# A change to a kernel

A Trainium2 kernel in Tile for eight cores. Each change is traced through the code before it is run; then its result is given, and at the end why.

## The inputs

From the reference program:

~~~python
kernel_name = 'mk_flamingo_gated_d1_seqx_r2_db0393'
~~~

The reference program's inputs, by name, type and shape, before any split over the cores:

~~~text
x: bfloat16 [16, 256, 512]
ctx_1024: bfloat16 [16, 256, 512]
g_xattn: bfloat16 [1]
g_ffn: bfloat16 [1]
L0_xattn_igate_w: bfloat16 [8, 1536]
L0_xattn_igate_b: bfloat16 [8]
L0_xattn_fgate_w: bfloat16 [8, 1536]
L0_xattn_fgate_b: bfloat16 [8]
L0_xattn_ln_scale: bfloat16 [512]
L0_ffn_router_w: bfloat16 [16, 512]
L0_ffn_expert_gate: bfloat16 [16, 512, 256]
L0_ffn_expert_up: bfloat16 [16, 512, 256]
L0_ffn_expert_down: bfloat16 [16, 256, 512]
L0_ffn_shared_gate: bfloat16 [512, 512]
L0_ffn_shared_up: bfloat16 [512, 512]
L0_ffn_shared_down: bfloat16 [512, 512]
~~~

## The kernel

This version passes the check below.

~~~python
from concourse import mybir
import concourse.bass as bass
from concourse.libnrt import PhysicalAddress, get_dma_mask_from_physical, logical_to_physical_core_id
F32 = mybir.dt.float32
F32R = mybir.dt.float32r
BF = mybir.dt.bfloat16
U32 = mybir.dt.uint32
ALU = mybir.AluOpType
ACTF = mybir.ActivationFunctionType
P = 128
D = 512
NH = 8
DH = 64
E = 16
CAP = 64
SL = E * CAP
def input_shard_spec():
    c = ("core_a", "core_b", "hbm")
    return {"x": (c, None, None), "ctx_1024": (c, None, None)}
def kernel(tc, ins, outs):
    nc = tc.nc
    V, S, G, T, SP = nc.vector, nc.scalar, nc.gpsimd, nc.tensor, nc.sync
    out = outs[0]
    ins = {k: v[tuple(slice(None) for _ in v.shape)] for k, v in ins.items()}
    from contextlib import ExitStack
    with ExitStack() as st:
        cp = st.enter_context(tc.sbuf_pool(name="const", bufs=1))
        wp = st.enter_context(tc.sbuf_pool(name="wts", bufs=1))
        pp = st.enter_context(tc.sbuf_pool(name="pers", bufs=1))
        k2 = st.enter_context(tc.sbuf_pool(name="work2", bufs=2))
        wr = st.enter_context(tc.sbuf_pool(name="wrot", bufs=5))
        t3 = st.enter_context(tc.sbuf_pool(name="t3", bufs=8))
        dmp = st.enter_context(tc.sbuf_pool(name="dmp", bufs=11))
        k3 = st.enter_context(tc.sbuf_pool(name="work3", bufs=4))
        k1 = st.enter_context(tc.sbuf_pool(name="work1", bufs=1))
        k4 = st.enter_context(tc.sbuf_pool(name="work4", bufs=4))
        psA = st.enter_context(tc.psum_pool(name="psA", bufs=6))
        psO = st.enter_context(tc.psum_pool(name="psO", bufs=1))
        blk = tc.block(schedule_with_timeline_sim=True)
        blk.__enter__()
        S.preload_act_table_set("natural_log_exp_and_others")
        def bank(dt=F32):
            n = 512 if dt != BF else 1024
            return psA.tile([P, n], dt, name="bk", tag="bk")
        xs = [pp.tile([P, 2, D], BF, name=f"x{b}") for b in range(2)]
        cs_ = [pp.tile([P, 2, D], BF, name=f"c{b}") for b in range(2)]
        graw = k4.tile([16, 3 * D], BF, name="graw", tag="graw", bufs=1)
        rraw = k4.tile([16, D], BF, name="rraw", tag="rraw", bufs=1)
        gbias = cp.tile([P, 16], BF, name="gbias")
        gg = cp.tile([P, 2], BF, name="gg")
        lnsc = k4.tile([P, D], BF, name="lnsc", tag="lnsc", bufs=1)
        def ldx(q, b, i):
            q.dma_start(out=xs[b][:, i, :], in_=ins["x"][b, i * P:(i + 1) * P, :])
        ldx(SP, 0, 0)
        S.dma_start(out=cs_[0][:], in_=ins["ctx_1024"][0].rearrange("(n p) d -> p n d", p=P))
        ldx(SP, 0, 1)
        S.dma_start(out=graw[0:8, :], in_=ins["L0_xattn_igate_w"])
        SP.dma_start(out=graw[8:16, :], in_=ins["L0_xattn_fgate_w"])
        SP.dma_start(out=xs[1][:], in_=ins["x"][1].rearrange("(n p) d -> p n d", p=P))
        SP.dma_start(out=cs_[1][:], in_=ins["ctx_1024"][1].rearrange("(n p) d -> p n d", p=P))
        SP.dma_start(out=gbias[:, 0:8], in_=ins["L0_xattn_igate_b"].unsqueeze(0).broadcast_to([P, 8]))
        SP.dma_start(out=gbias[:, 8:16], in_=ins["L0_xattn_fgate_b"].unsqueeze(0).broadcast_to([P, 8]))
        SP.dma_start(out=rraw[:], in_=ins["L0_ffn_router_w"])
        SP.dma_start(out=lnsc[:], in_=ins["L0_xattn_ln_scale"].unsqueeze(0).broadcast_to([P, D]))
        SP.dma_start(out=gg[:, 0:1], in_=ins["g_xattn"].unsqueeze(0).broadcast_to([P, 1]))
        SP.dma_start(out=gg[:, 1:2], in_=ins["g_ffn"].unsqueeze(0).broadcast_to([P, 1]))
        wsg = wp.tile([P, 4, D], BF, name="wsg")
        wsu = wp.tile([P, 4, D], BF, name="wsu")
        wsd = wp.tile([P, 4, D], BF, name="wsd")
        SP.dma_start(out=wsg[:], in_=ins["L0_ffn_shared_gate"].rearrange("(k p) i -> p k i", p=P))
        SP.dma_start(out=wsu[:], in_=ins["L0_ffn_shared_up"].rearrange("(k p) i -> p k i", p=P))
        def load_pair(pr):
            e = pr * 2
            tg = wr.tile([P, 2, 4, 256], BF, name="weg", tag="weg")
            tu = wr.tile([P, 2, 4, 256], BF, name="weu", tag="weu")
            td = wr.tile([P, 2, 2, D], BF, name="wed", tag="wed")
            SP.dma_start(out=tg[:], in_=ins["L0_ffn_expert_gate"][e:e + 2].rearrange("e (k p) i -> p e k i", p=P))
            SP.dma_start(out=tu[:], in_=ins["L0_ffn_expert_up"][e:e + 2].rearrange("e (k p) i -> p e k i", p=P))
            SP.dma_start(out=td[:], in_=ins["L0_ffn_expert_down"][e:e + 2].rearrange("e (k p) i -> p e k i", p=P))
            return tg, tu, td
        wpair = {pr: load_pair(pr) for pr in range(5)}
        SP.dma_start(out=wsd[:], in_=ins["L0_ffn_shared_down"].rearrange("(k p) i -> p k i", p=P))
        onesf = cp.tile([P, P], F32, name="onesf")
        V.memset(onesf[:], 1.0)
        idf = cp.tile([P, P], F32, name="idf")
        G.affine_select(out=idf[:], in_=onesf[:], pattern=[[1, P]], compare_op=ALU.is_equal, fill=0.0, base=0, channel_multiplier=-1)
        idb = cp.tile([P, P], BF, name="idb")
        V.tensor_copy(out=idb[:], in_=idf[:])
        mhalf = cp.tile([P, 2], F32, name="mhalf")
        V.memset(mhalf[:], -0.5)
        epsc = cp.tile([P, 2], F32, name="epsc")
        V.memset(epsc[:, 0:1], 1e-5)
        V.memset(epsc[:, 1:2], -2.0794415416798357)
        pm1 = cp.tile([P, NH, 2], F32, name="pm1")
        V.memset(pm1[:], -1.0)
        V.memset(pm1[:, :, 0:1], 1.0)
        onesb = cp.tile([P, P], BF, name="onesb")
        V.memset(onesb[:], 1.0)
        mneg = cp.tile([P, P], BF, name="mneg")
        V.memset(mneg[:], 0.0)
        zer = cp.tile([96, 256], F32, name="zer")
        V.memset(zer[:], 0.0)
        trif = cp.tile([P, P], F32, name="trif")
        G.affine_select(out=trif[:], in_=onesf[:], pattern=[[1, P]], compare_op=ALU.is_ge, fill=0.0, base=0, channel_multiplier=-1)
        sel8 = cp.tile([96, NH], F32, name="sel8")
        V.tensor_tensor(out=sel8[:], in0=idf[0:96, 0:8], in1=idf[0:96, 32:40], op=ALU.add)
        V.tensor_tensor(out=sel8[:], in0=sel8[:], in1=idf[0:96, 64:72], op=ALU.add)
        sel = cp.tile([96, NH, P], BF, name="sel")
        S.mul(out=sel[:], in_=sel8[:].unsqueeze(2).broadcast_to([96, NH, P]), mul=-1.0)
        aps = [pp.tile([P, 2, 3, 32], F32, name=f"ap{b}") for b in range(2)]
        for b in range(2):
            V.memset(aps[b][:], 0.0)
        G.affine_select(out=mneg[:], in_=mneg[:], pattern=[[1, P]], compare_op=ALU.is_ge, fill=-1e30, base=0, channel_multiplier=-1)
        trib = cp.tile([P, P], BF, name="trib")
        io16 = cp.tile([P, E], F32, name="io16")
        iot = cp.tile([P, CAP, E], BF, name="iot")
        wT = cp.tile([P, 12, 16], BF, name="wT")
        pw = bank(BF)
        for c in range(12):
            T.transpose(pw[:, c * 16:c * 16 + 16], graw[:, c * P:(c + 1) * P], idb[0:16, 0:16])
        V.tensor_scalar(out=wT[:, 0:4].rearrange("p a b -> p (a b)"), in0=pw[:, 0:64], scalar1=8.0, scalar2=None, op0=ALU.mult)
        V.tensor_copy(out=wT[:, 4:12].rearrange("p a b -> p (a b)"), in_=pw[:, 64:192])
        wrT = cp.tile([P, 4, 16], BF, name="wrT")
        tg2 = cp.tile([P, 2], F32, name="tg2")
        scx = cp.tile([P, D], F32, name="scx")
        def late_consts():
            G.affine_select(out=trib[:], in_=onesb[:], pattern=[[1, P]], compare_op=ALU.is_ge, fill=0.0, base=-1, channel_multiplier=-1)
            G.iota(iot[:], pattern=[[1, CAP], [0, E]], base=1, channel_multiplier=0, allow_small_or_imprecise_dtypes=True)
            G.iota(io16[:], pattern=[[1, E]], base=0, channel_multiplier=0, allow_small_or_imprecise_dtypes=True)
            pw = bank(BF)
            for c in range(4):
                T.transpose(pw[:, c * 16:c * 16 + 16], rraw[:, c * P:(c + 1) * P], idb[0:16, 0:16])
            V.tensor_copy(out=wrT[:].rearrange("p a b -> p (a b)"), in_=pw[:, 0:64])
            S.activation(out=tg2[:], in_=gg[:], func=ACTF.Exp, scale=2.0)
            V.tensor_scalar_add(out=tg2[:], in0=tg2[:], scalar1=1.0)
            V.reciprocal(out=tg2[:], in_=tg2[:])
            V.tensor_scalar(out=tg2[:], in0=tg2[:], scalar1=-2.0, scalar2=1.0, op0=ALU.mult, op1=ALU.add)
            V.tensor_scalar(out=scx[:], in0=lnsc[:], scalar1=tg2[:, 0:1], scalar2=None, op0=ALU.mult)
        def rstd2(mv, act, sixteen=False):
            rs = k4.tile([P, 2], F32, name="rs", tag="rs")
            if act:
                S.activation(out=rs[:], in_=mv[:, :, 1], func=ACTF.Ln, bias=epsc[:, 0:1])
                S.activation(out=rs[:], in_=rs[:], func=ACTF.Exp, scale=-0.5, bias=epsc[:, 1:2] if sixteen else 0.0)
            else:
                V.tensor_scalar(out=rs[:], in0=mv[:, :, 1], scalar1=1e-5, scalar2=None, op0=ALU.add)
                G.tensor_tensor(out=rs[:], in0=rs[:], in1=mhalf[:], op=ALU.pow)
            return rs
        def stats(srcs):
            mv = k4.tile([P, 2, 2], F32, name="mv", tag="mv")
            for i, s in enumerate(srcs):
                stt = k4.tile([P, 6], F32, name="bst", tag="bst")
                V.bn_stats(out=stt[:], in_=s)
                V.bn_aggr(out=mv[:, i, :], in_=stt[:])
            return mv
        st_ = [dict() for _ in range(2)]
        def stage1(b):
            d = st_[b]
            qh = t3.tile([P, 4, 256], BF, name="qh", tag="t3")
            ql = t3.tile([P, 4, 256], BF, name="ql", tag="t3")
            kT = t3.tile([P, 4, 256], BF, name="kT", tag="t3")
            va = pp.tile([P, 2, NH, 66], F32R, name=f"va{b}")
            gt = pp.tile([P, 2, 16], F32, name=f"gt{b}")
            d.update(qh=qh, ql=ql, kT=kT, va=va, gt=gt)
            mv = stats([xs[b][:, i, :] for i in range(2)])
            rs = rstd2(mv, True, True)
            for i in range(2):
                tsl = slice(i * P, (i + 1) * P)
                pk = bank(BF)
                for c in range(4):
                    T.transpose(pk[:, c * P:(c + 1) * P], cs_[b][:, i, c * P:(c + 1) * P], idb[:])
                S.copy(out=kT[:, :, tsl], in_=pk[:, 0:512].rearrange("p (c t) -> p c t", c=4))
            yield
            for i in range(2):
                tsl = slice(i * P, (i + 1) * P)
                q32 = k4.tile([P, D], F32, name="q32", tag="w512")
                V.tensor_scalar(out=q32[:], in0=xs[b][:, i, :], scalar1=mv[:, i, 0:1], scalar2=rs[:, i:i + 1], op0=ALU.subtract, op1=ALU.mult)
                pt = bank()
                for c in range(4):
                    T.transpose(pt[:, c * P:(c + 1) * P], q32[:, c * P:(c + 1) * P], idf[:])
                S.copy(out=qh[:, :, tsl], in_=pt[:].rearrange("p (c t) -> p c t", c=4))
                V.tensor_tensor(out=ql[:, :, tsl], in0=pt[:].rearrange("p (c t) -> p c t", c=4), in1=qh[:, :, tsl], op=ALU.subtract)
                yield
            pg = bank()
            for i in range(2):
                tsl = slice(i * P, (i + 1) * P)
                n = 0
                for (l, w0) in ((kT, 4), (kT, 8), (qh, 0), (ql, 0)):
                    for c in range(4):
                        T.matmul(pg[:, i * 16:i * 16 + 16], lhsT=l[:, c, tsl], rhs=wT[:, w0 + c, :], start=(n == 0), stop=(n == 15))
                        n += 1
            V.tensor_tensor(out=gt[:], in0=pg[:, 0:32].rearrange("p (i g) -> p i g", i=2), in1=gbias[:].unsqueeze(1).broadcast_to([P, 2, 16]), op=ALU.add)
            for i in range(2):
                G.tensor_copy(out=va[:, i, :, 0:64], in_=cs_[b][:, i, :].rearrange("p (h d) -> p h d", h=NH))
                G.tensor_copy(out=va[:, i, :, 64:66], in_=pm1[:])
            yield
        def stage2(b):
            d = st_[b]
            gt = d["gt"]
            f = gt[:, :, 8:16]
            ab = k2.tile([P, 2, 8], F32, name="ab", tag="ab")
            S.activation(out=ab[:], in_=f, func=ACTF.Abs)
            S.activation(out=ab[:], in_=ab[:], func=ACTF.Exp, scale=-1.0)
            S.activation(out=ab[:], in_=ab[:], func=ACTF.Ln, bias=1.0)
            lf = k2.tile([P, 2, 8], F32, name="lf", tag="lf")
            V.scalar_tensor_tensor(out=lf[:], in0=f, scalar=0.0, in1=ab[:], op0=ALU.min, op1=ALU.subtract)
            yield
            pc = bank()
            T.matmul(pc[:, 0:8], lhsT=trif[:], rhs=lf[:, 0, :], start=True, stop=True)
            T.matmul(pc[:, 8:16], lhsT=onesf[:], rhs=lf[:, 0, :], start=True, stop=False)
            T.matmul(pc[:, 8:16], lhsT=trif[:], rhs=lf[:, 1, :], start=False, stop=True)
            csb = k2.tile([P, 2, 8], F32, name="csb", tag="csb")
            ap = aps[b]
            for i in range(2):
                V.tensor_tensor(out=ap[:, i, :, 0:8], in0=gt[:, i, 0:8].unsqueeze(1).broadcast_to([P, 3, 8]),
                                in1=pc[:, i * 8:i * 8 + 8].unsqueeze(1).broadcast_to([P, 3, 8]), op=ALU.subtract)
            pa = bank()
            for i in range(2):
                T.transpose(pa[0:96, i * P:(i + 1) * P], ap[:, i].rearrange("p g h -> p (g h)"), idf[:])
            V.tensor_copy(out=csb[:], in_=pc[:, 0:16].rearrange("p (i h) -> p i h", i=2))
            yield
            M = k1.tile([96, 256], F32, name="M", tag="M")
            V.tensor_tensor_scan(out=M[:], data0=zer[:], data1=pa[0:96, 0:256], initial=-3e38, op0=ALU.add, op1=ALU.max)
            Ms = pp.tile([96, 256], BF, name=f"Ms{b}")
            r1 = k1.tile([96, 256], F32, name="r1", tag="r1")
            hb = k1.tile([96, 256], BF, name="hb", tag="hb")
            hb2 = k1.tile([96, 256], BF, name="hb2", tag="hb2")
            V.tensor_copy(out=hb[:], in_=M[:])
            S.copy(out=Ms[0:32], in_=M[0:32])
            V.tensor_tensor(out=r1[:], in0=M[:], in1=hb[:], op=ALU.subtract)
            S.copy(out=Ms[32:64], in_=r1[32:64])
            V.tensor_copy(out=hb2[64:96], in_=r1[64:96])
            V.tensor_tensor(out=Ms[64:96], in0=r1[64:96], in1=hb2[64:96], op=ALU.subtract)
            d.update(Ms=Ms, ap=ap, Dm=[None] * NH)
            yield
            pm = bank()
            for i in range(2):
                T.transpose(pm[:, i * 8:i * 8 + 8], M[0:8, i * P:(i + 1) * P], idf[0:8, 0:8])
            emx = pp.tile([P, 2, 8], F32, name=f"emx{b}")
            V.tensor_tensor(out=csb[:], in0=csb[:], in1=pm[:, 0:16].rearrange("p (i h) -> p i h", i=2), op=ALU.add)
            S.activation(out=emx[:], in_=csb[:], func=ACTF.Exp, scale=-1.0)
            V.tensor_scalar_add(out=emx[:], in0=emx[:], scalar1=1e-6)
            d.update(emx=emx)
            yield
        def dmat(b, h):
            d = st_[b]
            Ms, ap = d["Ms"], d["ap"]
            Dh = dmp.tile([P, 384], F32, name="Dm", tag="Dm")
            pb = bank()
            T.matmul(pb[:, 0:256], lhsT=sel[:, h, :], rhs=Ms[:, 0:256], start=True, stop=False)
            T.matmul(pb[:, 256:384], lhsT=sel[:, h, :], rhs=Ms[:, 128:256], start=False, stop=False)
            T.matmul(pb[:, 0:128], lhsT=idb[:], rhs=mneg[:], start=False, stop=False)
            T.matmul(pb[:, 256:384], lhsT=idb[:], rhs=mneg[:], start=False, stop=True)
            S.activation(out=Dh[:, 0:256], in_=pb[:, 0:256], func=ACTF.Exp, bias=ap[:, 0, 0, h:h + 1])
            S.activation(out=Dh[:, 256:384], in_=pb[:, 256:384], func=ACTF.Exp, bias=ap[:, 1, 0, h:h + 1])
            d["Dm"][h] = Dh
        def dmats(b):
            for h in range(NH):
                dmat(b, h)
                yield
        def stage3(b, early=False):
            d = st_[b]
            qh, ql, kT, va, emx = (d[k] for k in ("qh", "ql", "kT", "va", "emx"))
            hn = [k4.tile([P, NH, DH], F32, name="hn", tag="w512") for i in range(2)]
            bst = [k4.tile([P, 2, 6], F32, name="bsth", tag="bsth") for i in range(2)]
            for g in range(2):
                o = psO.tile([P, 2, 512], F32, name="po", tag="po")
                for pr in range(2):
                    hs = [g * 4 + pr * 2, g * 4 + pr * 2 + 1]
                    c = hs[0] // 2
                    sc = [bank(), bank()]
                    for (q, fl) in ((qh, 0), (ql, 1)):
                        for s, p0 in ((sc[0], 0), (sc[1], 64)):
                            ps = slice(p0, p0 + 64)
                            T.matmul(s[:, 0:256], lhsT=kT[ps, c, 0:128], rhs=q[ps, c, :], start=(fl == 0), stop=(fl == 1))
                    for (q, fl) in ((qh, 0), (ql, 1)):
                        for s, p0 in ((sc[0], 0), (sc[1], 64)):
                            ps = slice(p0, p0 + 64)
                            T.matmul(s[:, 256:384], lhsT=kT[ps, c, 128:256], rhs=q[ps, c, 128:256], start=(fl == 0), stop=(fl == 1))
                    if not early:
                        dmat(b, hs[0])
                        dmat(b, hs[1])
                    for j, h in enumerate(hs):
                        C = k3.tile([P, 384], F32R, name="C", tag="C")
                        V.tensor_tensor(out=C[:], in0=sc[j][:, 0:384], in1=d["Dm"][h][:], op=ALU.mult)
                        os = slice((h % 4) * 66, (h % 4) * 66 + 66)
                        T.matmul(o[:, 0, os], lhsT=C[:, 0:128], rhs=va[:, 0, h, :], start=True, stop=True)
                        T.matmul(o[:, 1, os], lhsT=C[:, 128:256], rhs=va[:, 0, h, :], start=True, stop=False)
                        T.matmul(o[:, 1, os], lhsT=C[:, 256:384], rhs=va[:, 1, h, :], start=False, stop=True)
                        yield
                ov = o[:, :, 0:264].rearrange("p i (h d) -> p i h d", h=4)
                den = k4.tile([P, 2, 4], F32, name="den", tag="den")
                V.scalar_tensor_tensor(out=den[:], in0=ov[:, :, :, 64], scalar=1e-6, in1=emx[:, :, g * 4:g * 4 + 4], op0=ALU.add, op1=ALU.max)
                V.scalar_tensor_tensor(out=den[:], in0=ov[:, :, :, 65], scalar=1e-6, in1=den[:], op0=ALU.add, op1=ALU.max)
                V.reciprocal(out=den[:], in_=den[:])
                for i in range(2):
                    V.tensor_tensor(out=hn[i][:, g * 4:g * 4 + 4, :], in0=ov[:, i, :, 0:64], in1=den[:, i].unsqueeze(2).broadcast_to([P, 4, 64]), op=ALU.mult)
                for i in range(2):
                    V.bn_stats(out=bst[i][:, g, :], in_=hn[i][:, g * 4:g * 4 + 4, :].rearrange("p h d -> p (h d)"))
                yield
            d["x1"] = [pp.tile([P, D], F32, name=f"x1{b}{i}") for i in range(2)]
            hf = [hn[i][:].rearrange("p h d -> p (h d)") for i in range(2)]
            mv = k4.tile([P, 2, 2], F32, name="mv", tag="mv")
            for i in range(2):
                V.bn_aggr(out=mv[:, i, :], in_=bst[i][:])
            rs = rstd2(mv, b == 0)
            for i in range(2):
                V.scalar_tensor_tensor(out=hf[i], in0=hf[i], scalar=mv[:, i, 0:1], in1=scx[:], op0=ALU.subtract, op1=ALU.mult)
            yield
            for i in range(2):
                V.scalar_tensor_tensor(out=d["x1"][i][:], in0=hf[i], scalar=rs[:, i:i + 1], in1=xs[b][:, i, :], op0=ALU.mult, op1=ALU.add)
            yield
        def stage4(b):
            d = st_[b]
            xh = t3.tile([P, 4, 256], BF, name="xh", tag="t3")
            xl = t3.tile([P, 4, 256], BF, name="xl", tag="t3")
            xnb = [pp.tile([P, D], BF, name=f"xnb{b}{i}") for i in range(2)]
            Pm = [k2.tile([P, CAP, E], BF, name="Pm", tag="Pm") for i in range(2)]
            Pw = [k2.tile([P, E, CAP], BF, name="Pw", tag="Pw") for i in range(2)]
            d.update(xh=xh, xnb=xnb, Pm=Pm, Pw=Pw)
            mv = stats([d["x1"][i][:] for i in range(2)])
            rs = rstd2(mv, b == 0)
            yield
            for i in range(2):
                tsl = slice(i * P, (i + 1) * P)
                xn = k4.tile([P, D], F32, name="xn", tag="w512")
                V.tensor_scalar(out=xn[:], in0=d["x1"][i][:], scalar1=mv[:, i, 0:1], scalar2=rs[:, i:i + 1], op0=ALU.subtract, op1=ALU.mult)
                G.tensor_copy(out=xnb[i][:], in_=xn[:])
                pt = bank()
                for c in range(4):
                    T.transpose(pt[:, c * P:(c + 1) * P], xn[:, c * P:(c + 1) * P], idf[:])
                S.copy(out=xh[:, :, tsl], in_=pt[:].rearrange("p (c t) -> p c t", c=4))
                V.tensor_tensor(out=xl[:, :, tsl], in0=pt[:].rearrange("p (c t) -> p c t", c=4), in1=xh[:, :, tsl], op=ALU.subtract)
                yield
            pl = bank()
            for i in range(2):
                tsl = slice(i * P, (i + 1) * P)
                n = 0
                for l in (xh, xl):
                    for c in range(4):
                        T.matmul(pl[:, i * 16:i * 16 + 16], lhsT=l[:, c, tsl], rhs=wrT[:, c, :], start=(n == 0), stop=(n == 7))
                        n += 1
            lg = k2.tile([P, 2, E], F32, name="lg", tag="lg")
            V.tensor_copy(out=lg[:], in_=pl[:, 0:32].rearrange("p (i e) -> p i e", i=2))
            mx = k2.tile([P, 2, 8], F32, name="mx", tag="mx")
            ix = k2.tile([P, 2, 8], U32, name="ix", tag="ix")
            for i in range(2):
                V.max_with_indices(out_max=mx[:, i], out_indices=ix[:, i], in_=lg[:, i])
            ixf = k2.tile([P, 2, 2], F32, name="ixf", tag="ixf")
            V.tensor_copy(out=ixf[:], in_=ix[:, :, 0:2])
            oh = k2.tile([P, 2, 2, E], BF, name="oh", tag="oh")
            V.tensor_tensor(out=oh[:].rearrange("p i k e -> p (i k) e"), in0=io16[:].unsqueeze(1).broadcast_to([P, 4, E]),
                            in1=ixf[:].rearrange("p i k -> p (i k)").unsqueeze(2).broadcast_to([P, 4, E]), op=ALU.is_equal)
            Mk = k2.tile([P, 2, E], BF, name="Mk", tag="Mk")
            V.tensor_tensor(out=Mk[:], in0=oh[:, :, 0], in1=oh[:, :, 1], op=ALU.add)
            pr = bank()
            T.matmul(pr[:, 0:16], lhsT=trib[:], rhs=Mk[:, 0, :], start=True, stop=True)
            T.matmul(pr[:, 16:32], lhsT=onesb[:], rhs=Mk[:, 0, :], start=True, stop=False)
            T.matmul(pr[:, 16:32], lhsT=trib[:], rhs=Mk[:, 1, :], start=False, stop=True)
            df = k2.tile([P, 2], F32, name="df", tag="df")
            V.tensor_tensor(out=df[:], in0=mx[:, :, 0], in1=mx[:, :, 1], op=ALU.subtract)
            S.activation(out=df[:], in_=df[:], func=ACTF.Tanh, scale=0.5)
            pos = k2.tile([P, 2, E], BF, name="pos", tag="pos")
            V.scalar_tensor_tensor(out=pos[:], in0=pr[:, 0:32].rearrange("p (i e) -> p i e", i=2), scalar=1.0, in1=Mk[:], op0=ALU.add, op1=ALU.mult)
            for i in range(2):
                V.tensor_tensor(out=Pm[i][:], in0=iot[:],
                                in1=pos[:, i].unsqueeze(1).broadcast_to([P, CAP, E]), op=ALU.is_equal)
            yield
            w1 = k2.tile([P, 2, 2], F32, name="w1", tag="w1")
            V.tensor_scalar(out=w1[:, :, 0], in0=df[:], scalar1=0.5, scalar2=0.5, op0=ALU.mult, op1=ALU.add)
            V.tensor_scalar(out=w1[:, :, 1], in0=df[:], scalar1=-0.5, scalar2=0.5, op0=ALU.mult, op1=ALU.add)
            wo = k2.tile([P, 2, 2, E], F32, name="wo", tag="wo")
            V.tensor_tensor(out=wo[:].rearrange("p i k e -> p (i k) e"), in0=oh[:].rearrange("p i k e -> p (i k) e"),
                            in1=w1[:].rearrange("p i k -> p (i k)").unsqueeze(2).broadcast_to([P, 4, E]), op=ALU.mult)
            wg = k2.tile([P, 2, E], BF, name="wg", tag="wg")
            V.tensor_tensor(out=wg[:], in0=wo[:, :, 0], in1=wo[:, :, 1], op=ALU.add)
            for i in range(2):
                G.tensor_tensor(out=Pw[i][:].rearrange("p e s -> p s e"), in0=Pm[i][:], in1=wg[:, i].unsqueeze(1).broadcast_to([P, CAP, E]), op=ALU.mult)
            yield
        def shared_up(b):
            d = st_[b]
            xh = d["xh"]
            ash = t3.tile([P, 4, 256], BF, name="ash", tag="t3")
            d["ash"] = ash
            for c0 in range(0, 4):
                gu = bank()
                for j, w in enumerate((wsg, wsu)):
                    for k in range(4):
                        T.matmul(gu[:, j * 256:(j + 1) * 256], lhsT=w[:, k, c0 * P:(c0 + 1) * P], rhs=xh[:, k, :], start=(k == 0), stop=(k == 3))
                sg = k4.tile([P, 256], BF, name="sg", tag="sg")
                S.activation(out=sg[:], in_=gu[:, 0:256], func=ACTF.Silu)
                V.tensor_tensor(out=ash[:, c0, :], in0=sg[:], in1=gu[:, 256:512], op=ALU.mult)
                yield
        def stage5(b, mine, order, evac):
            d = st_[b]
            xnb, Pm, Pw, ash = (d[k] for k in ("xnb", "Pm", "Pw", "ash"))
            xg = pp.tile([P, 4, SL], BF, name="xg", tag="xg")
            n = 0
            for s in range(2):
                for c in range(4):
                    pd = bank()
                    for i in range(2):
                        T.matmul(pd[:].rearrange("p (e s) -> p e s", e=8), lhsT=xnb[i][:, c * P:(c + 1) * P], rhs=Pm[i][:].rearrange("p s e -> p e s")[:, s * 8:(s + 1) * 8, :], start=(i == 0), stop=(i == 1))
                    evac(n)(out=xg[:, c, s * 512:(s + 1) * 512], in_=pd[:])
                    n += 1
                    yield
            Gt = pp.tile([P, 2, 8, P], BF, name="Gt", tag="Gt")
            y = pp.tile([P, 8, D], BF, name="y", tag="y")
            def gate_up(pr):
                tgw, tuw, tdw = wpair[pr]
                gu = bank()
                for j, w in enumerate((tgw, tuw)):
                    for e2 in range(2):
                        e = pr * 2 + e2
                        for c in range(2):
                            o0 = j * 256 + e2 * 128 + c * 64
                            for k in range(4):
                                T.matmul(gu[:, o0:o0 + 64], lhsT=w[:, e2, k, c * P:(c + 1) * P], rhs=xg[:, k, e * CAP:(e + 1) * CAP], start=(k == 0), stop=(k == 3))
                sg = k4.tile([P, 256], BF, name="sg", tag="sg")
                S.activation(out=sg[:], in_=gu[:, 0:256], func=ACTF.Silu)
                aT = k4.tile([P, 2, 2, 64], BF, name="aT", tag="aT")
                V.tensor_tensor(out=aT[:].rearrange("p a b c -> p (a b c)"), in0=sg[:], in1=gu[:, 256:512], op=ALU.mult)
                return aT
            def down(pr, aT, n):
                tdw = wpair[pr][2]
                py = bank()
                for c in range(2):
                    for e2 in range(2):
                        T.matmul(py[e2 * 64:(e2 + 1) * 64, :], lhsT=aT[:, e2, c, :], rhs=tdw[:, e2, c, :], start=(c == 0), stop=(c == 1))
                evac(n)(out=y[:, pr, :], in_=py[:])
            groups = [order[i:i + 2] for i in range(0, 8, 2)]
            prev = None
            for gi, gr in enumerate(groups):
                cur = []
                for pr in gr:
                    cur.append((pr, gate_up(pr)))
                    yield
                if gi == 1:
                    for i in range(2):
                        pg = bank(BF)
                        for c in range(8):
                            T.transpose(pg[:, c * P:(c + 1) * P], Pw[i][:].rearrange("p e s -> p (e s)")[:, c * P:(c + 1) * P], idb[:])
                        (S.copy if i else V.tensor_copy)(out=Gt[:, i].rearrange("p c t -> p (c t)"), in_=pg[:])
                        yield
                for n, (pr, aT) in enumerate(prev or []):
                    down(pr, aT, n)
                    yield
                prev = cur
            for n, (pr, aT) in enumerate(prev):
                down(pr, aT, n)
                yield
            for i in range(2):
                o = bank()
                for c in range(4):
                    T.matmul(o[:], lhsT=ash[:, c, i * P:(i + 1) * P], rhs=wsd[:, c, :], start=(c == 0), stop=False)
                for n, c in enumerate(order):
                    T.matmul(o[:], lhsT=Gt[:, i, c, :], rhs=y[:, c, :], start=False, stop=(n == 7))
                V.scalar_tensor_tensor(out=mine[:, i, :], in0=o[:], scalar=tg2[:, 1:2], in1=d["x1"][i][:], op0=ALU.mult, op1=ALU.add)
                yield
        def chain(*gs):
            for g in gs:
                yield from g
        def run(*gs):
            for g in gs:
                for _ in g:
                    pass
        def weave(a, na, b, nb):
            a, b = iter(a), iter(b)
            la = lb = True
            while la or lb:
                for _ in range(na):
                    if la:
                        la = next(a, a) is not a
                for _ in range(nb):
                    if lb:
                        lb = next(b, b) is not b
        mines = [pp.tile([P, 2, D], BF, name=f"mine{b}") for b in range(2)]
        alt = lambda n: (V.tensor_copy if n % 2 else S.copy)
        onA = lambda n: S.copy
        def lz(f, *a):
            yield from f(*a)
        def late():
            late_consts()
            yield
        run(stage1(0))
        weave(stage2(0), 1, lz(stage1, 1), 1)
        weave(stage3(0), 2, chain(late(), lz(stage2, 1)), 1)
        weave(stage4(0), 1, lz(dmats, 1), 2)
        def loads(prs):
            t = {}
            for pr in prs:
                e = pr * 2
                tg = wr.tile([P, 2, 4, 256], BF, name="weg", tag="weg")
                tu = wr.tile([P, 2, 4, 256], BF, name="weu", tag="weu")
                SP.dma_start(out=tg[:], in_=ins["L0_ffn_expert_gate"][e:e + 2].rearrange("e (k p) i -> p e k i", p=P))
                SP.dma_start(out=tu[:], in_=ins["L0_ffn_expert_up"][e:e + 2].rearrange("e (k p) i -> p e k i", p=P))
                t[pr] = (tg, tu)
            for pr in prs:
                e = pr * 2
                td = wr.tile([P, 2, 2, D], BF, name="wed", tag="wed")
                SP.dma_start(out=td[:], in_=ins["L0_ffn_expert_down"][e:e + 2].rearrange("e (k p) i -> p e k i", p=P))
                wpair[pr] = t[pr] + (td,)
        def weave2(a, b, counts):
            b = iter(b)
            for j, _ in enumerate(a):
                for _ in range(counts[j] if j < len(counts) else counts[-1]):
                    next(b, None)
            for _ in b:
                pass
        loads((5, 6, 7))
        weave2(chain(lz(stage3, 1, True), lz(stage4, 1)), chain(lz(shared_up, 0), lz(stage5, 0, mines[0], list(range(8)), onA)), [1] * 10 + [2, 3, 4, 3, 3, 4])
        loads((0, 1, 2))
        run(shared_up(1), stage5(1, mines[1], [3, 4, 5, 6, 7, 0, 1, 2], alt))
        blk.__exit__(None, None, None)
        ev = nc.dram_tensor("evbuf", [2, 8, P, 2 * D], BF, kind="Internal")
        phys = lambda l, nd: PhysicalAddress.from_phys(logical_to_physical_core_id(l, nd, trn_type="TRN2"))
        with tc.collective(replica_groups=[list(range(8))], shared_outs=[ev[b] for b in range(2)], sems=2) as cc:
            for b in range(2):
                mf = mines[b][:].rearrange("p n d -> p (n d)")
                for arm in tc.SwitchCoreId([mybir.EngineType.Pool, mybir.EngineType.SP], n=512):
                    rank = arm.logical % 8
                    base = arm.logical - rank
                    nd = arm.node_id_4
                    dst = logical_to_physical_core_id(base % 128, nd, trn_type="TRN2")
                    if rank:
                        pa = PhysicalAddress.from_phys(dst)
                        mask = get_dma_mask_from_physical(arm.pa.phys, dst)
                        cc.remote_dma(ev[b, rank], mf, remote_sem=cc.sems[b], pid=pa.pnc, routing_id=arm.pa.rid, dma_engine_mask=mask)
                    else:
                        cc.wait_entry_barrier(synchronizes=[ev[b]])
                        tot = 0
                        for r in range(1, 8):
                            src = logical_to_physical_core_id(base % 128 + r, nd, trn_type="TRN2")
                            tot += bin(get_dma_mask_from_physical(src, dst)).count("1")
                        cc.wait_inc(cc.sems[b], tot, acquire=[ev[b]])
                        SP.dma_start(out=out[b].rearrange("(n p) d -> p n d", p=P), in_=mines[b][:])
                        for r in range(1, 8):
                            SP.dma_start(out=out[2 * r + b].rearrange("(n p) d -> p n d", p=P), in_=ev[b, r].rearrange("p (n d) -> p n d", n=2))
~~~

## The check

Each version is built for the chip and then run in the instruction-level simulator with its race detector on. The run must end, and the outputs must be finite and agree with the reference within bounds. A version can fail by a data race, a semaphore race, a deadlock, NaN or inf, wrong values, a read of memory that it has not written, or a refusal by the build. The simulator fills memory that was never written with NaN and refuses most reads of bytes that still belong to an earlier tile. Tile gives a tile its slot at its first write; tiles of one tag take their slots in the order in which the code first writes them, while other ready work may be reordered; a deadlock over slots is found when the kernel is built.

## Change 1, to the kernel above

~~~diff
--- before.py
+++ after.py
@@ -153,6 +153,8 @@
                 V.bn_aggr(out=mv[:, i, :], in_=stt[:])
             return mv
         st_ = [dict() for _ in range(2)]
+        cmax = pp.tile([P, 2], F32, name="cmax")
+        cint = pp.tile([1, 1], mybir.dt.int32, name="cint")
         def stage1(b):
             d = st_[b]
             qh = t3.tile([P, 4, 256], BF, name="qh", tag="t3")
@@ -356,26 +358,81 @@
             T.matmul(pr[:, 0:16], lhsT=trib[:], rhs=Mk[:, 0, :], start=True, stop=True)
             T.matmul(pr[:, 16:32], lhsT=onesb[:], rhs=Mk[:, 0, :], start=True, stop=False)
             T.matmul(pr[:, 16:32], lhsT=trib[:], rhs=Mk[:, 1, :], start=False, stop=True)
+            T.matmul(pr[:, 32:48], lhsT=onesb[:], rhs=Mk[:, 0, :], start=True, stop=False)
+            T.matmul(pr[:, 32:48], lhsT=onesb[:], rhs=Mk[:, 1, :], start=False, stop=True)
             df = k2.tile([P, 2], F32, name="df", tag="df")
             V.tensor_tensor(out=df[:], in0=mx[:, :, 0], in1=mx[:, :, 1], op=ALU.subtract)
             S.activation(out=df[:], in_=df[:], func=ACTF.Tanh, scale=0.5)
-            pos = k2.tile([P, 2, E], BF, name="pos", tag="pos")
+            pos = pp.tile([P, 2, E], BF, name=f"pos{b}")
             V.scalar_tensor_tensor(out=pos[:], in0=pr[:, 0:32].rearrange("p (i e) -> p i e", i=2), scalar=1.0, in1=Mk[:], op0=ALU.add, op1=ALU.mult)
             for i in range(2):
                 V.tensor_tensor(out=Pm[i][:], in0=iot[:],
                                 in1=pos[:, i].unsqueeze(1).broadcast_to([P, CAP, E]), op=ALU.is_equal)
             yield
+            V.reduce_max(out=cmax[:, b:b + 1], in_=pr[:, 32:48], axis=mybir.AxisListType.X)
             w1 = k2.tile([P, 2, 2], F32, name="w1", tag="w1")
             V.tensor_scalar(out=w1[:, :, 0], in0=df[:], scalar1=0.5, scalar2=0.5, op0=ALU.mult, op1=ALU.add)
             V.tensor_scalar(out=w1[:, :, 1], in0=df[:], scalar1=-0.5, scalar2=0.5, op0=ALU.mult, op1=ALU.add)
             wo = k2.tile([P, 2, 2, E], F32, name="wo", tag="wo")
             V.tensor_tensor(out=wo[:].rearrange("p i k e -> p (i k) e"), in0=oh[:].rearrange("p i k e -> p (i k) e"),
                             in1=w1[:].rearrange("p i k -> p (i k)").unsqueeze(2).broadcast_to([P, 4, E]), op=ALU.mult)
-            wg = k2.tile([P, 2, E], BF, name="wg", tag="wg")
+            wg = pp.tile([P, 2, E], BF, name=f"wg{b}")
+            d.update(pos=pos, wg=wg)
             V.tensor_tensor(out=wg[:], in0=wo[:, :, 0], in1=wo[:, :, 1], op=ALU.add)
             for i in range(2):
                 G.tensor_tensor(out=Pw[i][:].rearrange("p e s -> p s e"), in0=Pm[i][:], in1=wg[:, i].unsqueeze(1).broadcast_to([P, CAP, E]), op=ALU.mult)
             yield
+        def extra_round(b):
+            d = st_[b]
+            xnb, pos, wg = d["xnb"], d["pos"], d["wg"]
+            Pm = [t3.tile([P, CAP, E], BF, name="xPm", tag="t3") for i in range(2)]
+            Pw = [t3.tile([P, E, CAP], BF, name="xPw", tag="t3") for i in range(2)]
+            V.tensor_scalar(out=pos[:], in0=pos[:], scalar1=float(-CAP), scalar2=None, op0=ALU.add)
+            for i in range(2):
+                V.tensor_tensor(out=Pm[i][:], in0=iot[:], in1=pos[:, i].unsqueeze(1).broadcast_to([P, CAP, E]), op=ALU.is_equal)
+                V.tensor_tensor(out=Pw[i][:].rearrange("p e s -> p s e"), in0=Pm[i][:], in1=wg[:, i].unsqueeze(1).broadcast_to([P, CAP, E]), op=ALU.mult)
+            xg = pp.tile([P, 4, SL], BF, name="xg", tag="xg")
+            Gt = pp.tile([P, 2, 8, P], BF, name="Gt", tag="Gt")
+            y = pp.tile([P, 8, D], BF, name="y", tag="y")
+            for s in range(2):
+                for c in range(4):
+                    pd = bank()
+                    for i in range(2):
+                        T.matmul(pd[:].rearrange("p (e s) -> p e s", e=8), lhsT=xnb[i][:, c * P:(c + 1) * P], rhs=Pm[i][:].rearrange("p s e -> p e s")[:, s * 8:(s + 1) * 8, :], start=(i == 0), stop=(i == 1))
+                    V.tensor_copy(out=xg[:, c, s * 512:(s + 1) * 512], in_=pd[:])
+            for i in range(2):
+                pg = bank(BF)
+                for c in range(8):
+                    T.transpose(pg[:, c * P:(c + 1) * P], Pw[i][:].rearrange("p e s -> p (e s)")[:, c * P:(c + 1) * P], idb[:])
+                V.tensor_copy(out=Gt[:, i].rearrange("p c t -> p (c t)"), in_=pg[:])
+            for e in range(E):
+                tg = t3.tile([P, 4, 256], BF, name="xtg", tag="t3")
+                tu = t3.tile([P, 4, 256], BF, name="xtu", tag="t3")
+                td = t3.tile([P, 2, D], BF, name="xtd", tag="t3")
+                SP.dma_start(out=tg[:], in_=ins["L0_ffn_expert_gate"][e].rearrange("(k p) i -> p k i", p=P))
+                SP.dma_start(out=tu[:], in_=ins["L0_ffn_expert_up"][e].rearrange("(k p) i -> p k i", p=P))
+                SP.dma_start(out=td[:], in_=ins["L0_ffn_expert_down"][e].rearrange("(k p) i -> p k i", p=P))
+                gu = bank()
+                for j, w in enumerate((tg, tu)):
+                    for c in range(2):
+                        o0 = j * 128 + c * 64
+                        for k in range(4):
+                            T.matmul(gu[:, o0:o0 + 64], lhsT=w[:, k, c * P:(c + 1) * P], rhs=xg[:, k, e * CAP:(e + 1) * CAP], start=(k == 0), stop=(k == 3))
+                sg = k4.tile([P, 256], BF, name="sg", tag="sg")
+                S.activation(out=sg[:, 0:128], in_=gu[:, 0:128], func=ACTF.Silu)
+                aT = k4.tile([P, 2, 2, 64], BF, name="aT", tag="aT")
+                V.tensor_tensor(out=aT[:, 0].rearrange("p b c -> p (b c)"), in0=sg[:, 0:128], in1=gu[:, 128:256], op=ALU.mult)
+                py = bank()
+                q = slice((e % 2) * 64, (e % 2) * 64 + 64)
+                for c in range(2):
+                    T.matmul(py[q, :], lhsT=aT[:, 0, c, :], rhs=td[:, c, :], start=(c == 0), stop=(c == 1))
+                V.tensor_copy(out=y[q, e // 2, :], in_=py[q, :])
+            for i in range(2):
+                o = bank()
+                for c in range(8):
+                    T.matmul(o[:], lhsT=Gt[:, i, c, :], rhs=y[:, c, :], start=(c == 0), stop=(c == 7))
+                acc = mines[0][:, i, :] if b == 0 else d["x1"][i][:]
+                V.scalar_tensor_tensor(out=acc, in0=o[:], scalar=tg2[:, 1:2], in1=acc, op0=ALU.mult, op1=ALU.add)
         def shared_up(b):
             d = st_[b]
             xh = d["xh"]
@@ -508,6 +565,15 @@
                 pass
         loads((5, 6, 7))
         weave2(chain(lz(stage3, 1, True), lz(stage4, 1)), chain(lz(shared_up, 0), lz(stage5, 0, mines[0], list(range(8)), onA)), [1] * 10 + [2, 3, 4, 3, 3, 4])
+        V.tensor_tensor(out=cint[:], in0=cmax[0:1, 0:1], in1=cmax[0:1, 1:2], op=ALU.max)
+        blk.__exit__(None, None, None)
+        cnt = nc.values_load(cint[0:1, 0:1], min_val=0, max_val=256)
+        with tc.If(cnt > CAP):
+            with tc.For_i(0, 3, 1):
+                for b in range(2):
+                    extra_round(b)
+        blk = tc.block(schedule_with_timeline_sim=True)
+        blk.__enter__()
         loads((0, 1, 2))
         run(shared_up(1), stage5(1, mines[1], [3, 4, 5, 6, 7, 0, 1, 2], alt))
         blk.__exit__(None, None, None)
~~~

### Trace

1. The hunks, in order.
   - New persistent tiles `cmax` ([P,2] F32) and `cint` ([1,1] int32).
   - `stage4` adds two matmuls into `pr[:, 32:48]`. `pos` and `wg` move from `work2` to one persistent tile per batch, and a `reduce_max` into `cmax[:, b:b+1]` follows a yield.
   - New `extra_round(b)` uses tag `t3` (8 slots), the single-slot tags `xg`, `Gt`, `y`, the tags `sg`, `aT`, and `bank()`.
   - The driver writes `cint`, closes the block, loads `cnt`, runs `If`/`For_i`, and opens a new block before `loads((0, 1, 2))`.

2. Extra matmuls. Could the third group harm the first two in the bank? `pr[:, 0:16]` and `pr[:, 16:32]` are both complete before `pr[:, 32:48]` issues `start=True`. The Trainium skill's PSUM page says that clears bits over the bank and leaves the data. The next matmul is the same group's second, on columns whose bits its first has just set, so it adds. The result is ones times `Mk`: the count per expert over 256 tokens, identical on all partitions. K=128 and N=16 are legal.

3. `pr` across the yield. Could the held bank starve the six? `reduce_max` reads `pr` first after the yield and depends only on the PE matmuls. Nothing it needs must first obtain a new bank, so the bank is released. VectorE may read PSUM, one tensor input, and the reduction is along the free axis. It is a max, not a low-precision sum.

4. `cint`. Column 0 is written by `stage4(0)` and column 1 by `stage4(1)`. Both generators are exhausted by the two weaves before `V.tensor_tensor(out=cint[:] ...)`. Both inputs start at partition 0, and the fp32 count (at most 256) converts to int32 exactly. `values_load` reads exactly the one element written, after the block has closed, with bounds 0 to 256, which the count cannot exceed. The printed code carries no manual semaphore here; Tile tracks the read after the write.

5. `pos` and `wg` moved. Names `pos0`, `pos1`, `wg0`, `wg1` give separate tags. Each is written once in `stage4(b)`, and `d.update(pos=pos, wg=wg)` publishes them before any use in `extra_round`. The old readers (`Pm`, `Pw`) are in the same function and use the new names. No read is left on the old tiles.

6. Space, since the pools look full. Bytes per partition, before the change:
   - const 10560, wts 12288, pers 56448, wrot 61440, t3 16384
   - dmp 16896, work3 6144, work1 3072, work4 18176, work2 10432
   - total 211840

   Added: `cmax` 32, `cint` 32, `pos` 2×64, `wg` 2×64, so 320. Removed from work2: two slots each of `pos` and `wg`, so 256. Net +64 gives 211904, and about 900 bytes stay free. New `t3` tiles are 64·16·2, 4·256·2 and 2·512·2 bytes, all 2048, the existing slot size.

7. `t3` slots at the `If`. Do live tiles leave too few? The order is three for batch 0, three for batch 1, `xh`/`xl` of batch 0, `ash` of batch 0, then `xh`/`xl` of batch 1. At the branch only `xh` of batch 1 still has a later reader, `shared_up(1)`. Seven slots are free. A round writes `xPm`, `xPw`, `xPm`, `xPw`, then three per expert: 4+3=7 even before any release. The `xPm` pair is freed after the `xg` matmuls and the `xPw` pair after the transposes. Expert 1 takes freed slots; expert 15 reuses those of finished experts. Batch 1's round comes after batch 0's. No cycle forms.

8. Single-slot tags. Batch 0's `xg`, `Gt`, `y` from `stage5(0)` have had their last reads before the branch. Inside the body, batch 1's `xg` waits for batch 0's gate/up matmuls, which need no batch 1 tile. `stage5(1)` takes them after the `If`. The wait is one-way.

9. Are all bytes read in the round written? `xg` is filled for s=0,1 and c=0..3. `Gt` is filled for both i. For `y`, e=0 writes partitions 0–63 of row 0, e=1 writes 64–127, and e=15 finishes row 7. Only `sg[:, 0:128]` and `aT[:, 0]` are written, and only those are read. `gu` columns run 0–255: gate at 0–127, up at 128–255. `py[q, :]` is read only in the quadrants written. Each stop flag closes its own group before the next group opens in that bank, so no partial sum is lost.

10. Values when taken. `pos` holds 1..count, or 0 where unselected. The loop subtracts 64 per trip: trip 0 maps 65..128 to 1..64, trip 1 maps 129..192, trip 2 maps 193..256. Unselected values reach −64, −128, −192. All are integers of magnitude at most 256, exact in bf16. `tg2[:, 1:2]` times the extra output is added to `mines[0]` after `stage5(0)`, or to `x1` of batch 1. Is `x1` read elsewhere in between? `stage4(1)` has finished with it, and `stage5(1)` reads it only in its final add, so the extra term appears once. Scaling matches the first round's.

11. Would the branch alter an accepted answer? If a count exceeded 64, the original dropped those tokens and still passed; whether the reference drops them is not printed. The mean count is 256·2/16 = 32, so a count above 64 would need a large skew, and the branch is most likely skipped. With it skipped, the arithmetic is that of the original.

12. The new block split. `loads((0, 1, 2))` still precedes `stage5(1)`, whose order starts 3,4,5,6,7 with 0,1,2 last. Slots of `weg` are five: pairs 3–7 stay live and 0–2 take the three freed by pairs 0–2 of batch 0. `wed` behaves alike. Pairs 5–7 are loaded before the branch and unaffected. Of the tiles live over the branch, `Pm`, `Pw`, `xnb` and `xh` keep their slots, and the round writes none of these. `blk` is rebound and closed once more. Each core branches on its own count, with no collective inside the branch, so divergence cannot strand a peer.

13. Weighing. The riskiest new access is the `t3` allocation beside the live `xh`, closed by one live slot plus seven needed out of eight. Next is the register load of `cint`, closed by the full write just before it. The remaining doubt is how the builder takes a loop nested in a branch, and the unseen reference capacity. The forecast is a pass.

Verdict before the run: it passes the check (chance of passing: 77 in 100).

### Result

The version deadlocked.

~~~text
concourse.bass_interp.DeadlockException: Deadlock detected!
Tile xPm_1564 (needed by I-1551, BassTileConditionalBlock from kernel.py::571) is waiting for a slot of tag 't3' of pool 't3' (bufs=8); only 1 of that tag's slots is held (by xh_1163), but this control-flow block can't start until as many are free as its body uses.
If the tiles on a line above must be live at the same time, raise bufs= for their tag or give some of them another tag.
Core 0, ins I-2724, BassTileConditionalBlock from kernel.py::579 deadlocked waiting for instruction I-2713, InstTensorScalarPtr from kernel.py::435 to complete in instruction I-2724
Core 0, ins I-2724, BassTileConditionalBlock from kernel.py::579 deadlocked waiting for instruction I-2723, InstTensorScalarPtr from kernel.py::435 to complete in instruction I-2724
Core 0, ins I-2724, BassTileConditionalBlock from kernel.py::579 deadlocked waiting for instruction I-2678, InstDMACopy from kernel.py::414 to start in instruction I-2724
Core 0, ins I-2724, BassTileConditionalBlock from kernel.py::579 deadlocked waiting for instruction I-2697, InstActivation from kernel.py::422 to start in instruction I-2724
Core 0, ins I-2724, BassTileConditionalBlock from kernel.py::579 deadlocked waiting for instruction I-2159, InstTensorCopy from kernel.py::402 to start in instruction I-2724
Core 0, ins I-2724, BassTileConditionalBlock from kernel.py::579 deadlocked waiting for instruction I-2197, InstTensorCopy from kernel.py::407 to start in instruction I-2724
Core 0, ins I-2724, BassTileConditionalBlock from kernel.py::579 deadlocked waiting for instruction I-2238, InstTensorCopy from kernel.py::429 to start in instruction I-2724
Core 0, ins I-2724, BassTileConditionalBlock from kernel.py::579 deadlocked waiting for instruction I-2699, InstTensorTensor from kernel.py::424 to start in instruction I-2724
[cut]
~~~

## Trying a fix

The message says that tag t3, with bufs=8, has one slot held by xh_1163, and that the conditional block of line 571, `with tc.If(cnt > CAP):`, cannot start until as many are free as its body uses. The holder is the `xh` of `stage4(1)`: `shared_up(1)` reads it only after the branch. Seven slots are free, but `extra_round` writes 4 + 3·16 = 52 t3 tiles per batch, so the body likely counts all eight. Step 7 let expert tiles reuse slots as they finish, yet the whole block needs its slots beforehand. The reader of `xh` comes after the block, so neither moves. The change's `tag="t3"` tiles set this off. This repair leaves all eight free; moving this one tile keeps the round's buffering. The message's tail is cut.

~~~diff
--- before.py
+++ after.py
@@ -314,5 +314,5 @@
         def stage4(b):
             d = st_[b]
-            xh = t3.tile([P, 4, 256], BF, name="xh", tag="t3")
+            xh = (k4 if b else t3).tile([P, 4, 256], BF, name="xh", tag="w512" if b else "t3")
             xl = t3.tile([P, 4, 256], BF, name="xl", tag="t3")
             xnb = [pp.tile([P, D], BF, name=f"xnb{b}{i}") for i in range(2)]
~~~

Batch 1's `xh` takes one of four `w512` slots; its 4·256·2 = 2048 bytes equal that tag's size, so space does not grow. After it only the second `xn` is written there, and both `hn` tiles are dead by then. `extra_round` uses no `w512`, and its `sg`, `aT`, `xg`, `Gt`, `y` and banks have no holder across the branch. The remaining risk is a fault in the nested loop or register load that the deadlock hid. Chance of passing: 83 in 100.

The patched version deadlocked.

~~~text
concourse.bass_interp.DeadlockException: Deadlock detected!
Tile weg_2725 (needed by I-2727, InstDMACopy from kernel.py::551) is waiting for a slot of tag 'weg' (without tag= or offset=, a tile's tag is its name) of pool 'wrot' (bufs=5); all of that tag's slots are held by weg_177, weg_183, weg_836, weg_840, weg_844.
Tile weu_2726 (needed by I-2728, InstDMACopy from kernel.py::552) is waiting for a slot of tag 'weu' (without tag= or offset=, a tile's tag is its name) of pool 'wrot' (bufs=5); all of that tag's slots are held by weu_178, weu_184, weu_837, weu_841, weu_845.
Tile wed_2737 (needed by I-2738, InstDMACopy from kernel.py::557) is waiting for a slot of tag 'wed' (without tag= or offset=, a tile's tag is its name) of pool 'wrot' (bufs=5); all of that tag's slots are held by wed_179, wed_185, wed_848, wed_850, wed_852.
[cut]
~~~

### A second try, on top of the first

The t3 wait is gone, so the first cause held; a fault it hid now shows. The message says that weg_2725, weu_2726 and wed_2737, written by `loads`, find all five slots of their tags held. The rest is cut. By the order of the code the waiters belong to `loads((0, 1, 2))` in the new block, and the holders are pairs 3 to 7, written in the first block and read again by `stage5(1)`. With one block, pair 3's release by `gate_up` freed a slot for pair 0. The change's second `tc.block` splits that: likely a tile from the first block gives its slot back only once the whole second block ends, and that block waits for it. This repair leaves no pair live across the split: pairs 3 to 7 are loaded again after it.

~~~diff
--- before.py
+++ after.py
@@ -575,4 +575,5 @@
         blk = tc.block(schedule_with_timeline_sim=True)
         blk.__enter__()
+        loads((3, 4, 5, 6, 7))
         loads((0, 1, 2))
         run(shared_up(1), stage5(1, mines[1], [3, 4, 5, 6, 7, 0, 1, 2], alt))
~~~

The old pairs now have their last reads in `stage5(0)`, so five slots per tag are free for pairs 3 to 7, and pairs 0 to 2 wait for gate, up and down reads inside the same block. Those reads need no later load, so no cycle forms; space and values are unchanged. No other tag written after the branch is filled by older live tiles. The risk is that the slot rule is inferred and the message's tail unseen. Chance of passing: 80 in 100.

The patched version passed the check.

The pass confirms that reloading pairs 3 to 7 ends the `wrot` deadlock and, with `xh` in `w512`, cures both slot faults in the check; the patched version was not run on a chip. That a slot returns only when the later block ends was inferred, not printed. Given up: weights kept across the branch, for 15 more DMAs. The second hunk was not tested alone.

## Why change 1 failed

The first message gives the rule: a conditional starts only when as many slots of a tag are free as its body uses. The second `tc.block` in turn waits for instructions of `extra_round`. Before the change only `xl` and `ash` of batch 1 asked for a `t3` slot after that `xh`, and no branch stood before its reader.

The second fault fits a rule that is inferred, since no message prints it: a tile written in one block and read in a later one holds its slot until the later block ends, so that block cannot refill the slot. A single block around both loads and reads protected the `wrot` tags before the change; there a release within the block freed the slot. Tiles such as `xnb` cross the split harmlessly, because nothing after it asks for their slots.

The build stops while the instructions are being ordered, so no program exists and nothing reaches a chip.

The trace in hindsight. Step 7 went wrong. It found the right holder ("only `xh` of batch 1 still has a later reader") but closed with "4+3=7 even before any release" and "No cycle forms". It assumed that slots are handed out one at a time inside the branch, as in straight-line code. Counting the whole body, 104 tiles against 8 slots, beside one tile whose reader follows the `If`, would have shown the clash. Step 13 repeated the error with "one live slot plus seven needed out of eight".

Step 12 missed the second fault. It let pairs 0–2 "take the three freed by pairs 0–2 of batch 0", but `loads((5, 6, 7))` had already taken those. The new loads needed slots of pairs 3–5, whose last reads stand in the same new block, and the step did not ask when that block gives them back. The patched version loads those pairs inside it.

Step 11's remark that the branch is most likely skipped is no help, since slots are settled at build time. Step 8's one-way wait holds for `xg`, `Gt` and `y`: nothing of batch 0's is still to be read after the branch.

To carry over. When a conditional or loop body allocates from a rotating tag, compare the slots its whole body uses with `bufs` minus every tile of that tag that is written before the block and not read again until after it. When a block is split, check also that the later block does not need to refill a slot held by a tile written before the split and last read inside that block.
